# A change to a kernel

A Trainium2 kernel in raw Bass. Each change is traced through the code before it is run; then its result is given, and at the end why.

## The inputs

From the reference program:

~~~python
kernel_name = 'mk_adaln_ffn_d4_seqx_r8_fb1cd3'
~~~

The reference program's inputs, by name, type and shape:

~~~text
x: float32 [4, 256, 256]
fside_BxSxS_0: float32 [4, 256, 256]
cond_512: float32 [4, 64]
L0_cond_w: float32 [256]
L0_cond_u: float32 [256]
L0_ffn_w_gate: float32 [1024, 256]
L0_ffn_w_up: float32 [1024, 256]
L0_ffn_w_down: float32 [256, 1024]
L1_cond_w: float32 [256]
L1_cond_u: float32 [256]
L1_ffn_rw1: float32 [256, 128]
L1_ffn_rw2: float32 [128, 8]
L1_ffn_w1: float32 [8, 256, 1024]
L1_ffn_b1: float32 [8, 1024]
L1_ffn_w2: float32 [8, 1024, 256]
L1_ffn_b2: float32 [8, 256]
L2_cond_w: float32 [256]
L2_cond_u: float32 [256]
L2_ffn_wq_gate: int32 [704, 256]
L2_ffn_s_gate: float32 [704]
L2_ffn_wq_up: int32 [704, 256]
L2_ffn_s_up: float32 [704]
L2_ffn_wq_down: int32 [256, 704]
L2_ffn_s_down: float32 [256]
L3_cond_w: float32 [256]
L3_cond_u: float32 [256]
L3_ffn_ln_w: float32 [256]
L3_ffn_ln_b: float32 [256]
L3_ffn_W1: float32 [1024, 256]
L3_ffn_b1: float32 [1024]
L3_ffn_W2: float32 [256, 1024]
L3_ffn_b2: float32 [256]
~~~

## The kernel

This version passes the check below. Parts that the changes do not touch are left out, as marked.

~~~python
from contextlib import ExitStack
import concourse.bass as bass
from concourse import mybir
P = 128
ALU = mybir.AluOpType
ACT = mybir.ActivationFunctionType
F32 = mybir.dt.float32
BF16 = mybir.dt.bfloat16
I32 = mybir.dt.int32
U32 = mybir.dt.uint32
AX = mybir.AxisListType
MAGIC = 1.5 * 2.0 ** 23
def bass_adaln_ffn_stack(nc: bass.Bass, A, out: bass.AP):
    B, S, C = A["x_bsc"].shape[0], 256, 256
    NT = B * S
    T = NT // P
    KC = C // P
    L = 4
    H0 = 1024
    HC0 = H0 // P
    E = A["moe_w1"].shape[0]
    HI = A["moe_w1"].shape[2]
    IC = HI // P
    HC2 = A["q_gateT"].shape[1] // P
    HQ = HC2 * P
    H3 = 1024
    HC3 = H3 // P
    NB = C // 32
    RING = 3
    TILES = (2 * NT + E) // P + E
    with ExitStack() as ctx:
        def sb(name, shape, dt=F32):
            return ctx.enter_context(nc.sbuf_tensor(name, shape, dt))
# ... lines 34 to 36 left out
        v = sb("v", [P, KC, NT])
        ek = sb("ek", [P, KC, NT])
# ... lines 39 to 51 stand in the diff
        small = sb("small", [P, 1200])
        wu = sb("wu", [P, 2, L, KC])
        ew = sb("ew", [P, L, KC])
        cond = sb("cond", [P, B, A["cond"].shape[1]])
# ... lines 56 to 61 stand in the diff
        ps = [ctx.enter_context(nc.psum_tensor(f"bank{i}", [P, 512], F32)) for i in range(8)]
        wgu = big[:, 0:4096].rearrange("p (m k h) -> p m k h", m=2, k=KC)
        wd = big[:, 4096:6144].rearrange("p (c n) -> p c n", c=HC0)
# ... lines 65 to 68 left out
        q2 = [big[:, 14336:14848].bitcast(BF16), yT[:, 0, 0:512].bitcast(BF16)]
        q2T = [w.bitcast(BF16).rearrange("p (c t) -> p c t", c=HC0) for w in (big[:, 14848:15360], yT[:, 1, 512:1024])]
# ... lines 71 to 79 stand in the diff
        EW = B1_AT + HI
        hT = yT[:].rearrange("p k t -> p (k t)")[:, 0:HI].rearrange("p (c t) -> p c t", c=IC)
# ... lines 82 to 108 stand in the diff
        ss = small[:, 0:8]
        amax = small[:, 8:16]
        r_ = small[:, 16:24]
# ... lines 112 to 119 left out
        cb = sb("cb", [2 * E, C])
# ... lines 121 to 132 left out
        top = small[:, 576:592].rearrange("p (k t) -> p k t", k=2)
# ... lines 134 to 150 left out
        ex3 = small[:, 864:1120].rearrange("p (k n) -> p k n", k=4)
# ... lines 152 to 157 left out
        sgu = small[:, 848:860].rearrange("p (m c) -> p m c", m=2)
        st3 = small[:, 1120:1168].rearrange("p (t s) -> p t s", t=T)
        mv3 = small[:, 1168:1184].rearrange("p (t s) -> p t s", t=T)
        pexp = small[:, 1184:1192]
        hrT = db
        NAMES = """zeroed zero_fill ld_v ld_small ld_w ld_w3 ld_cb r1_tr y1_ready y1_tr cum_ready pos_ready
# ... lines 164 to 168 left out
            silu_ready z_ready sq2 amax2 rms2_in rms2_pow scale2 q2_magic q2_ready q2_tr q2T_ready
# ... lines 170 to 177 stand in the diff
        ld_yr = [sem(f"ld_yr_{i}") for i in range(T)]
# ... lines 179 to 190 stand in the diff
                dve.wait_ge(yg_stored[j % 2], 16 * (j // 2))
            ve.tensor_copy(yo[:, j % 2], ps[7][:, 0:C]).then_inc(s["yo_ready"], 1)
        def add_down(dve, ve, i):
# ... lines 194 to 205 stand in the diff
                bank = ps[b][:].bitcast(BF16)
                for j in range(8):
                    if b < 2:
                        src = w3q[:, 0, j * C + b * P:j * C + (b + 1) * P]
                    else:
                        c, k = 4 * (b - 2) + j // 2, j % 2
# ... lines 212 to 230 stand in the diff
            sp.dma_start(cond[:], A["cond"].unsqueeze(0).to_broadcast([P, B, A["cond"].shape[1]])).then_inc(s["ld_small"], 16)
            sp.dma_start(wu[:], A["wu_cols"]).then_inc(s["ld_small"], 16)
            sp.dma_start(sgu, A["s_gu"]).then_inc(s["ld_small"], 16)
            sp.dma_start(yT[:], A["xT"].rearrange("(k p) t -> p k t", p=P)).then_inc(s["ld_xt"], 16)
            for m, n in enumerate(("gateT", "upT")):
                sp.dma_start(wgu[:, m], A[n].rearrange("(k p) h -> p k h", p=P)).then_inc(s["ld_wgu"], 16)
            sp.dma_start(wd, A["downT"].rearrange("(c p) n -> p c n", p=P)).then_inc(s["ld_wd"], 16)
            sp.dma_start(x[:], A["x_bsc"].rearrange("b (s p) c -> p (b s) c", p=P)).then_inc(s["ld_x"], 16)
            sp.dma_start(rw1[:], A["rw1"].rearrange("(k p) n -> p k n", p=P)).then_inc(s["ld_router"], 16)
            sp.dma_start(rw2[:], A["rw2"]).then_inc(s["ld_router"], 16)
            sp.dma_start(cb[E:2 * E, :], A["moe_b2"]).then_inc(s["ld_b2"], 16)
# ... lines 242 to 245 left out
            for e in range(E):
                if e == RING:
                    sp.wait_ge(s["table_ready"], 1)
                if e >= RING:
                    last = sp.value_load(table[0:1, 2 * TILES + e - RING:2 * TILES + e - RING + 1], min_val=1, max_val=TILES)
                    sp.wait_ge(s["ps2_ready"], last)
                at = (e % RING) * EW
                sp.dma_start(big[:, at:at + W2_AT].rearrange("p (k i) -> p k i", k=KC),
                             A["moe_w1"][e].rearrange("(k p) i -> p k i", p=P)).then_inc(s["ld_w"], 16)
                sp.dma_start(big[:, at + W2_AT:at + B1_AT].rearrange("p (c n) -> p c n", c=IC),
# ... lines 256 to 274 stand in the diff
                sp.dma_start(out_v[:, i], x[:, i]).then_inc(s["stored"], 16)
            sp.wait_ge(s["stored"], 16 * T)
        @block.gpsimd
        def _(pool):
            gp = nc.gpsimd
            steps = [0]
            def link(ins):
                steps[0] += 1
                ins.then_inc(s["pool_step"], 1)
                pool.wait_ge(s["pool_step"], steps[0])
# ... lines 285 to 324 left out
            def power(i, src_sem, n, dst, src, dst_sem):
                pool.wait_ge(src_sem, n)
                gp.tensor_tensor(dst, src, pexp[:, 0:dst.shape[1]], ALU.pow).then_inc(dst_sem, 1)
# ... lines 328 to 350 left out
            for n in range(5, 2 * L):
# ... lines 352 to 357 stand in the diff
                half = ex_w[m][:, 1].unsqueeze(2).to_broadcast([P, 64, 32])
                link(gp.tensor_tensor(w3v, w3v, half, ALU.add))
                gp.tensor_tensor(w3q[:, m].rearrange("p (n j) -> p n j", j=32), w3v, half, ALU.subtract).then_inc(s["w3q"], 1)
            for b in range(2):
                pool.wait_ge(yg_stored[b], 16 * (TILES // 2))
            pool.wait_ge(s["crow_ready"], 1)
            pool.wait_ge(s["ratio_ready"], 2 * L)
            gp.indirect_dma_start(out=cb[0:E, :], out_offset=None, in_=YG,
                                  in_offset=bass.IndirectOffsetOnAxis(ap=crow_i[0:E, :], axis=0)).then_inc(s["ld_cb"], 16)
            for i in range(T):
                for k in range(2):
# ... lines 369 to 375 stand in the diff
            steps = [0]
            def link(ins):
                steps[0] += 1
                ins.then_inc(s["act_step"], 1)
                act.wait_ge(s["act_step"], steps[0])
            act.wait_ge(s["ld_small"], 48)
            link(sc.activation(ew[:], wu[:, 0], ACT.Exp))
            sc.activation(ew[:], ew[:], ACT.Exp, scale=-1.0).then_inc(s["ew_ready"], 1)
            act.wait_ge(s["tf_sum"], 1)
            sc.activation(tf[:, 1], tf[:, 0], ACT.Exp).then_inc(s["tf_ready"], 1)
# ... lines 386 to 399 left out
            for m in range(3):
                src = wgu[:, m] if m < 2 else wd
                dst = wgu_t[:, m] if m < 2 else wd_t
# ... lines 403 to 409 left out
            for m in range(3):
# ... lines 411 to 413 left out
                dst = wgu_t[:, m] if m < 2 else wd_t
# ... lines 415 to 477 left out
            def copy_xT(j):
# ... lines 479 to 481 left out
                sc.activation(ygT[:, j % 2].rearrange("p k t -> p (k t)"), ps[0][:, 0:C], ACT.Copy).then_inc(s["xt_copy"], 1)
            def store_yo(j):
                act.wait_ge(s["yo_ready"], j + 1)
                act.dma_start(YG[j * P:(j + 1) * P, :], yo[:, j % 2]).then_inc(yg_stored[j % 2], 16)
# ... lines 486 to 492 stand in the diff
                    act.wait_ge(s["hb_ready"], 2 * j + h + 1)
                    sc.activation(h1[:, h * 512:(h + 1) * 512], h1[:, h * 512:(h + 1) * 512], ACT.Gelu).then_inc(s["h1_ready"], 1)
# ... lines 495 to 497 left out
                    store_yo(j - 1)
# ... lines 499 to 529 stand in the diff
            steps = [0]
            def link(ins):
                steps[0] += 1
                ins.then_inc(s["dve_step"], 1)
                dve.wait_ge(s["dve_step"], steps[0])
# ... lines 535 to 627 left out
            for i in range(T):
                dve.wait_ge(s["stat_sq"], 2 * (i // 2) + 2)
                ve.tensor_reduce(amax[:, i:i + 1], ps[i // 2][:, (i % 2) * C:(i % 2 + 1) * C], AX.X, ALU.max,
                                 apply_absolute_value=True).then_inc(s["stat_max"], 1)
# ... lines 632 to 652 left out
            for q in range(T // 2 + 1):
                c = slice(2 * q, 2 * q + 2)
                if q < T // 2:
# ... lines 656 to 661 left out
                    for i in (2 * q, 2 * q + 1):
                        dve.wait_ge(s["z_ready"], 2 * i + 2)
                        ve.tensor_reduce(amax[:, i:i + 1], z[:, i % 4], AX.X, ALU.max,
                                         apply_absolute_value=True).then_inc(s["amax2"], 1)
# ... lines 666 to 757 left out
            def block_scales(n=64, ex3=ex3):
                link(ve.tensor_scalar(ex3[:, 0, 0:n].bitcast(I32), ex3[:, 0, 0:n].bitcast(I32), 0x7F800000, None, ALU.bitwise_and))
                link(ve.tensor_scalar(ex3[:, 0, 0:n], ex3[:, 0, 0:n], 2.0 ** -120, None, ALU.max))
                ve.tensor_scalar(ex3[:, 1, 0:n], ex3[:, 0, 0:n], MAGIC / 64.0, None, ALU.mult)
                return ve.tensor_scalar(ex3[:, 2, 0:n], ex3[:, 0, 0:n], 127.0 / 64.0, None, ALU.mult)
# ... lines 763 to 766 left out
            for j in range(TILES):
# ... lines 768 to 774 left out
                elif 19 <= j < 23:
                    m = (j - 19) // 2
                    w3v = w3nat[m].rearrange("p (n j) -> p n j", j=32)
                    if j == 19:
                        dve.wait_ge(s["ld_w3"], 32)
                    if j % 2:
                        link(ve.tensor_reduce(ex_w[m][:, 0], w3v, AX.X, ALU.max, apply_absolute_value=True))
                        link(block_scales(64, ex_w[m]))
# ... lines 783 to 866 stand in the diff
            pe.wait_ge(s["wabs"], 1)
            pe.wait_ge(s["consts"], 1)
            te.matmul(ps[7][:, 0:3], onesf[:], wsum, start=True, stop=True).then_inc(s["wabs_sum"], 1)
# ... lines 870 to 895 left out
            for q in range(T // 2 + 1):
# ... lines 897 to 899 left out
                if q >= 1:
# ... lines 901 to 908 left out
                    for i in (2 * q - 2, 2 * q - 1):
# ... lines 910 to 912 left out
# ... lines 913 to 924 stand in the diff
                        ins = te.transpose(ps[bank + i // 2][:, (i % 2) * C + k * P:(i % 2) * C + (k + 1) * P],
                                           ratio[:, l % 2, k, tile_cols(i)], identf[:])
                    if i % 2:
                        ins.then_inc(dst_sem, 1)
            pe.wait_ge(s["ratio_ready"], 4)
# ... lines 930 to 999 left out
            down_tile(TILES - 1, before)
            transpose_w3(pe, te)
# ... lines 1002 to 1059 stand in the diff
    from concourse.bass_utils import run_bass_kernel_spmd as run
    a = {k: np.asarray(w) for k, w in inputs.items()}
    B, S, C = a["x"].shape
# ... lines 1063 to 1066 left out
    hq = -(-a["L2_ffn_s_gate"].shape[0] // 128) * 128
# ... lines 1068 to 1096 left out
    A = {n[3:]: nc.dram_tensor(n, w.shape, mybir.dt.from_np(w.dtype), kind="ExternalInput").ap()
# ... lines 1098 to 1102 left out
~~~

## The check

Each version is built for the chip and then run in the instruction-level simulator with its race detector on. The run must end, and the outputs must be finite and agree with the reference within bounds. A version can fail by a data race, a semaphore race, a deadlock, NaN or inf, wrong values, a read of memory that it has not written, or a refusal by the build. The simulator fills memory that was never written with NaN and refuses most reads of bytes that still belong to an earlier tile. The race detector takes semaphore waits and drains, with what follows from them, as order. Queue order serves between TensorE's matmuls and transposes, except in the row-tile case below; on another engine it does not order a compute instruction's write after an earlier compute instruction's read, whatever the distance. It also counts as data races, when nothing orders them, two engines on one PSUM bank and 32-partition quadrant, reads included; two matmuls from different row tiles of one tiling mode into one bank and quadrant; and two Pool instructions in which different Q7 cores both read or both write the same 16 partitions, the cores being counted from each operand's start partition. A wait on an engine's compute instruction covers its earlier compute instructions. Most reads of SBUF or PSUM bytes last written under another tensor's name are refused, padding included.

## Change 1, to the kernel above

~~~diff
--- before.py
+++ after.py
@@ -39,13 +39,10 @@
         ekv = sb("ekv", [P, KC, NT])
         g = sb("g", [P, 2, KC, NT])
         y1 = sb("y1", [P, T, C])
-        nf = sb("nf", [P, NT])
-        nb = sb("nb", [P, NT])
-        df = sb("df", [P, NT])
-        db = sb("db", [P, NT])
-        gv = sb("gv", [P, NT])
-        decay = sb("decay", [P, NT + 1])
-        template = sb("template", [P, NT + 1])
+        scr = sb("scr", [P, 7360])
+        nf, nb, df, db, gv = (scr[:, i * NT:(i + 1) * NT] for i in range(5))
+        decay = scr[:, 5 * NT:6 * NT + 1]
+        template = scr[:, 6 * NT + 8:7 * NT + 9]
         ratio = sb("ratio", [P, 2, KC, NT])
         yT = sb("yT", [P, KC, NT])
         big = sb("big", [P, 16384])
@@ -56,6 +53,7 @@
         tf = sb("tf", [P, 4, B])
         identf = sb("identf", [P, P])
         identb = sb("identb", [P, P], BF16)
+        pick = sb("pick", [P, P], BF16)
         onesf = sb("onesf", [P, P])
         magic = sb("magic", [P, 2])
         w3T = sb("w3T", [P, 2, KC * H3], BF16)
@@ -71,9 +69,9 @@
         q0 = yT[:, 0].bitcast(BF16).rearrange("p (t c) -> p t c", t=T)
         squares = yT[:, 1, 0:512].bitcast(BF16)
         POOL_SUMS = (2, 3, 5, 6, 7)
-        gvs = [big[:, 15360:16384] if n == 1 else gv[:] for n in range(2 * L)]
+        gvs = [big[:, 15360:16384] if n == 1 else gv for n in range(2 * L)]
         inv_at = lambda n: yT[:, 0] if n == 4 else inv0[n % 2]
-        den = [df[:], nf[:]]
+        den = [df, nf]
         inv0 = [y1[:, 4 * k:4 * k + 4].rearrange("p t c -> p (t c)") for k in range(2)]
         silu0 = big[:, 15360:16384].rearrange("p (b n) -> p b n", b=2)
         W2_AT, B1_AT = KC * HI, KC * HI + IC * C
@@ -82,27 +80,29 @@
         h1 = yT[:].rearrange("p k t -> p (k t)")[:, HI:2 * HI]
         gcT = big[0:2 * E, RING * EW:RING * EW + NT]
         yr = [y1[:], g[:, 0].rearrange("p k (a c) -> p (k a) c", c=C)]
-        qgu = big[:, 0:2 * KC * HQ].rearrange("p (m k h) -> p m k h", m=2, k=KC)
-        qd = big[:, 3072:3072 + HC2 * C].rearrange("p (c n) -> p c n", c=HC2)
-        h2T = big[:, 4608:4608 + HC2 * NT].rearrange("p (c t) -> p c t", c=HC2)
-        silu2 = big[:, 10752:11776].rearrange("p (b n) -> p b n", b=2)
-        sdrow = big[:, 11776:12032]
-        lnw = big[:, 12032:12288]
-        lnb = big[:, 12288:12544]
-        b1row = big[0:1, 12544:13568]
-        b2row = big[0:1, 13568:13824]
-        y3 = big[:, 0:2048].rearrange("p (t c) -> p t c", t=T)
-        xh = big[:, 2048:4096].rearrange("p (t c) -> p t c", t=T)
-        res = big[:, 4096:5120].bitcast(BF16).rearrange("p (t c) -> p t c", t=T)
-        hb = big[:, 5120:6144].bitcast(BF16).rearrange("p (t c) -> p t c", t=T)
-        hq = big[:, 6144:7168].bitcast(BF16).rearrange("p (t c) -> p t c", t=T)
-        hqT = big[:, 7168:8192].bitcast(BF16).rearrange("p (k t) -> p k t", k=KC)
-        a3 = big[:, 8192:9216].bitcast(BF16).rearrange("p (b n) -> p b n", b=2)
-        gl3 = big[:, 9216:10240].bitcast(BF16).rearrange("p (b n) -> p b n", b=2)
-        m3 = df
-        q3 = big[:, 10240:10752].bitcast(BF16)
-        q3T = big[:, 10752:11776].bitcast(BF16).rearrange("p (b c t) -> p b c t", b=2, c=HC3)
-        o3 = big[:, 13824:14080]
+        qgu = scr[:, 0:3072].rearrange("p (m k h) -> p m k h", m=2, k=KC)
+        qd = scr[:, 3072:4608].rearrange("p (c n) -> p c n", c=HC2)
+        sdrow = scr[:, 4608:4864]
+        lnw = scr[:, 4864:5120]
+        brf = scr[:, 5120:6400]
+        lnb = scr[:, 6400:6656]
+        br = scr[:, 6656:7296].bitcast(BF16)
+        G = T // 2
+        h2T = [big[:, 1536 * j:1536 * (j + 1)].rearrange("p (c t) -> p c t", c=HC2) for j in range(2)]
+        silu2 = [big[:, 3072 + 256 * j:3328 + 256 * j] for j in range(3)]
+        y3 = [big[:, 3840 + 512 * j:4352 + 512 * j] for j in range(2)]
+        res = big[:, 4864:5888].bitcast(BF16).rearrange("p (t c) -> p t c", t=T)
+        xh = big[:, 5888:6400].rearrange("p (t c) -> p t c", t=2)
+        hb = big[:, 6400:6656].bitcast(BF16).rearrange("p (t c) -> p t c", t=2)
+        hq = [big[:, 6656 + 256 * j:6912 + 256 * j].bitcast(BF16).rearrange("p (t c) -> p t c", t=2) for j in range(2)]
+        hqT = [big[:, 7168 + 256 * j:7424 + 256 * j].bitcast(BF16).rearrange("p (k t) -> p k t", k=KC) for j in range(2)]
+        a3 = [big[:, 7680 + 512 * j:8192 + 512 * j].bitcast(BF16) for j in range(2)]
+        gl3 = [big[:, 8704 + 512 * j:9216 + 512 * j].bitcast(BF16) for j in range(2)]
+        m3 = big[:, 9728:10752]
+        q3 = [big[:, 10752 + 512 * j:11264 + 512 * j].bitcast(BF16) for j in range(2)]
+        q3T = [big[:, 11776 + 512 * j:12288 + 512 * j].bitcast(BF16).rearrange("p (c t) -> p c t", c=HC3) for j in range(2)]
+        ob = [big[:, 12800 + 128 * j:12928 + 128 * j].bitcast(BF16) for j in range(2)]
+        ob2 = big[:, 13056:13184].bitcast(BF16)
         w3nat = [ek[:].rearrange("p k t -> p (k t)"), ekv[:].rearrange("p k t -> p (k t)")]
         w3q = v[:].rearrange("p k t -> p (k t)").bitcast(BF16).rearrange("p (m n) -> p m n", m=2)
         r3t = g[:, 1].rearrange("p k t -> p (k t)").rearrange("p (t c) -> p t c", t=T)
@@ -170,8 +170,8 @@
             down_ready x_l0 xt_tr sig1 yT_ready rh_ready rh_gelu logits lg_shift lg_exp masks_ready counts
             gate_ready gcT_tr gcT_ready ps1_ready ps2_ready x_l1 bias_ready l1_done clamped2 w3amax w3exp
             w3q w3t w3_copy l2_int xt2_tr sig2 y2T_ready gu2_ready silu2_ready h2_ready down2 x_l2 scaled2
-            r3_tr r3_copy sig3 y3_ready var3 pow3 ln3 hq3 hq3_tr hq3T u3_ready a3_ready g3_ready q3_ready
-            q3_add q3_addin q3_tr q3T_ready d3_ready o3_ready x_done stored""".split()
+            r3_tr r3_copy sig3 y3_ready var3 pow3 hq3 hq3_tr hq3T u3_ready a3_ready g3_ready q3_ready
+            q3_tr q3T_ready d3_ready ob_ready x_done stored w3_copy2 r3_copy2 bias_added l3_rows br_ready""".split()
         s = {n: sem(n) for n in NAMES}
         ld_xg = [sem(f"ld_xg_{i}") for i in range(3)]
         yg_stored = [sem(f"yg_stored_{i}") for i in range(2)]
@@ -179,12 +179,6 @@
         block = ctx.enter_context(nc.Block())
         def tile_cols(i):
             return slice(i * P, (i + 1) * P)
-        def copy_q3T(act, sc, i):
-            act.wait_ge(s["q3_tr"], i + 1)
-            if i >= 2:
-                act.wait_ge(s["d3_ready"], i - 1)
-            sc.activation(q3T[:, i % 2], ps[4 + i % 2][:].bitcast(BF16).rearrange("p (c t) -> p c t", c=HC3),
-                          ACT.Copy).then_inc(s["q3T_ready"], 1)
         def copy_yo(dve, ve, j):
             dve.wait_ge(s["ps2_ready"], j + 1)
             if j >= 2:
@@ -194,12 +188,6 @@
             dve.wait_ge(s["down_ready"], i + 1)
             ve.scalar_tensor_tensor(x[:, i], ps[2 + i % 2][:, 0:C], fx[:, 1, i:i + 1], x[:, i],
                                     ALU.mult, ALU.add).then_inc(s["x_l0"], 1)
-        def finish_tile(dve, ve, link, i):
-            dve.wait_ge(s["d3_ready"], i + 1)
-            ob = o3.bitcast(BF16)
-            link(ve.tensor_copy(ob[:, 0:C], ps[6 + i % 2][:, 0:C]))
-            link(ve.tensor_tensor(ob[:, C:2 * C], ob[:, 0:C], res[:, i], ALU.add))
-            ve.tensor_tensor(x[:, i], x[:, i], ob[:, C:2 * C], ALU.add).then_inc(s["x_done"], 1)
         def transpose_w3(pe, te):
             pe.wait_ge(s["w3q"], 2)
             for b in range(4):
@@ -212,19 +200,6 @@
                         src = w3q[:, 1, k * H3 + c * P:k * H3 + (c + 1) * P]
                     ins = te.transpose(bank[:, j * P:(j + 1) * P], src, identb[:])
                 ins.then_inc(s["w3t"], 1)
-        def down3(pe, te, i):
-            pe.wait_ge(s["q3_ready"], i + 1)
-            if i >= 2:
-                pe.wait_ge(s["q3T_ready"], i - 1)
-            for c in range(HC3):
-                ins = te.transpose(ps[4 + i % 2][:].bitcast(BF16)[:, c * P:(c + 1) * P], q3[:, c * P:(c + 1) * P], identb[:])
-            ins.then_inc(s["q3_tr"], 1)
-            pe.wait_ge(s["q3T_ready"], i + 1)
-            if i >= 2:
-                pe.wait_ge(s["x_done"], i - 1)
-            for c in range(HC3):
-                te.matmul(ps[6 + i % 2][:, 0:C], q3T[:, i % 2, c], w3T[:, 1, c * C:(c + 1) * C], start=(c == 0), stop=False)
-            te.matmul(ps[6 + i % 2][:, 0:C], onesf[0:1, :], b2row, start=False, stop=True).then_inc(s["d3_ready"], 1)
         @block.sync
         def _(sp):
             sp.dma_start(v[:], A["kT"].rearrange("(k p) t -> p k t", p=P)).then_inc(s["ld_v"], 16)
@@ -256,19 +231,6 @@
                              A["moe_w2"][e].rearrange("(c p) n -> p c n", p=P)).then_inc(s["ld_w"], 16)
                 sp.dma_start(big[:, at + B1_AT:at + EW], A["moe_b1"][e:e + 1].to_broadcast([P, HI])).then_inc(s["ld_w"], 16)
                 sp.wait_ge(s["ld_w"], 48 * (e + 1))
-            sp.wait_ge(s["ratio_ready"], 2 * L)
-            sp.dma_start(w3nat[0].rearrange("p (c k) -> p c k", c=HC3),
-                         A["w3a"].rearrange("(c p) k -> p c k", p=P)).then_inc(s["ld_w3"], 16)
-            sp.dma_start(w3nat[1].rearrange("p (c k) -> p c k", c=KC),
-                         A["w3b"].rearrange("(c p) k -> p c k", p=P)).then_inc(s["ld_w3"], 16)
-            sp.wait_ge(s["ps2_ready"], TILES)
-            for m, n in enumerate(("q_gateT", "q_upT")):
-                sp.dma_start(qgu[:, m].bitcast(I32), A[n].rearrange("(k p) h -> p k h", p=P)).then_inc(s["ld_l2"], 16)
-            sp.dma_start(qd.bitcast(I32), A["q_downT"].rearrange("(c p) n -> p c n", p=P)).then_inc(s["ld_l2"], 16)
-            for dst, n in ((sdrow, "s_down"), (lnw, "ln_w"), (lnb, "ln_b")):
-                sp.dma_start(dst, A[n].unsqueeze(0).to_broadcast([P, C])).then_inc(s["ld_l3rows"], 16)
-            sp.dma_start(b1row, A["b3a"].unsqueeze(0)).then_inc(s["ld_l3rows"], 16)
-            sp.dma_start(b2row, A["b3b"].unsqueeze(0)).then_inc(s["ld_l3rows"], 16)
             out_v = out.rearrange("b (s p) c -> p (b s) c", p=P)
             for i in range(T):
                 sp.wait_ge(s["x_done"], i + 1)
@@ -352,6 +314,15 @@
                 make_g(n)
                 sum_den(n)
                 sum_num(n)
+            link(gp.memset(pick[:], 0.0))
+            for row in (0, 64, 96):
+                gp.memset(pick[row:row + 1, :], 1.0)
+            pool.wait_ge(s["ld_l3rows"], 16 * 5)
+            link(gp.tensor_copy(br, brf))
+            link(gp.tensor_tensor(brf[64:P], brf[64:P], br[64:P], ALU.subtract))
+            link(gp.tensor_copy(br[64:P], brf[64:P]))
+            link(gp.tensor_tensor(brf[96:P], brf[96:P], br[96:P], ALU.subtract))
+            gp.tensor_copy(br[96:P], brf[96:P]).then_inc(s["br_ready"], 1)
             for m in range(2):
                 pool.wait_ge(s["w3exp"], m + 1)
                 w3v = w3nat[m].rearrange("p (n j) -> p n j", j=32)
@@ -369,7 +340,8 @@
                     gp.indirect_dma_start(out=yr[k][:, i], out_offset=None, in_=YG,
                                           in_offset=bass.IndirectOffsetOnAxis(ap=posi[:, k, i:i + 1], axis=0))\
                       .then_inc(ld_yr[i], 16)
-            power(0, s["var3"], 1, r_, ss, s["pow3"])
+            for p in range(G):
+                power(p, s["var3"], p + 1, r_[:, 2 * p:2 * p + 2], ss[:, 2 * p:2 * p + 2], s["pow3"])
         @block.scalar
         def _(act):
             sc = nc.scalar
@@ -486,7 +458,26 @@
             for j in range(3):
                 load_xg(j)
             copy_xT(0)
+            def load_w3():
+                act.wait_ge(s["ratio_ready"], 2 * L)
+                act.dma_start(w3nat[0].rearrange("p (c k) -> p c k", c=HC3),
+                              A["w3a"].rearrange("(c p) k -> p c k", p=P)).then_inc(s["ld_w3"], 16)
+                act.dma_start(w3nat[1].rearrange("p (c k) -> p c k", c=KC),
+                              A["w3b"].rearrange("(c p) k -> p c k", p=P)).then_inc(s["ld_w3"], 16)
+            def load_l2():
+                for m, n in enumerate(("q_gateT", "q_upT")):
+                    act.dma_start(qgu[:, m].bitcast(I32), A[n].rearrange("(k p) h -> p k h", p=P)).then_inc(s["ld_l2"], 16)
+                act.dma_start(qd.bitcast(I32), A["q_downT"].rearrange("(c p) n -> p c n", p=P)).then_inc(s["ld_l2"], 16)
+            def load_rows():
+                for dst, n in ((sdrow, "s_down"), (lnw, "ln_w"), (lnb, "ln_b"), (brf[:, 0:H3], "b3a"), (brf[:, H3:H3 + C], "b3b")):
+                    act.dma_start(dst, A[n].unsqueeze(0).to_broadcast([P, A[n].shape[0]])).then_inc(s["ld_l3rows"], 16)
             for j in range(TILES):
+                if j == 18:
+                    load_w3()
+                elif j == 19:
+                    load_rows()
+                elif j == 20:
+                    load_l2()
                 if j + 1 < TILES:
                     copy_xT(j + 1)
                 for h in range(2):
@@ -499,31 +490,83 @@
                 act.wait_ge(s["hT_tr"], 2 * j + 1)
                 sc.activation(hT[:, 0:4], ps[5][:].rearrange("p (c t) -> p c t", c=4), ACT.Copy).then_inc(s["hT_copy"], 1)
             store_yo(TILES - 1)
-            for n in range(4):
-                act.wait_ge(s["xt2_tr"], n + 1)
-                sc.activation(yT[:, n % 2, (n // 2) * 512:(n // 2 + 1) * 512], ps[(4, 5, 0, 1)[n]][:], ACT.Sigmoid).then_inc(s["sig2"], 1)
-            for n in range(2 * HC2):
-                c = n % HC2
+            for b in range(2, 4):
+                act.wait_ge(s["w3t"], b + 1)
+                sc.activation(w3T[:, 1, (b - 2) * 1024:(b - 1) * 1024], ps[b][:].bitcast(BF16), ACT.Copy).then_inc(s["w3_copy2"], 1)
+            for b in range(2, 4):
+                act.wait_ge(s["r3_tr"], b + 1)
+                sc.activation(r3t[:, 2 * b:2 * b + 2].rearrange("p t c -> p (t c)"), ps[4 + b][:], ACT.Copy).then_inc(s["r3_copy2"], 1)
+            def sigmoid_l2(p):
+                act.wait_ge(s["xt2_tr"], p + 1)
+                sc.activation(yT[:, :, 256 * p:256 * (p + 1)], ps[7 * p % 3][:].rearrange("p (k t) -> p k t", k=KC),
+                              ACT.Sigmoid).then_inc(s["sig2"], 1)
+            def sigmoid_l3(p):
+                act.wait_ge(s["x_l2"], p + 1)
+                if p >= 2:
+                    act.wait_ge(s["y3_ready"], p - 1)
+                sc.activation(y3[p % 2], x[:, 2 * p:2 * p + 2].rearrange("p t c -> p (t c)"), ACT.Sigmoid).then_inc(s["sig3"], 1)
+            def silu_l2(p, c):
+                n = HC2 * p + c
                 act.wait_ge(s["gu2_ready"], n + 1)
-                if n >= 2:
-                    act.wait_ge(s["h2_ready"], n - 1)
-                sc.activation(silu2[:, n % 2], ps[4 + 2 * (n % 2)][:], ACT.Silu,
+                if n >= 3:
+                    act.wait_ge(s["h2_ready"], n - 2)
+                sc.activation(silu2[n % 3], ps[(7 * p + 1 + c) % 3][:, 0:256], ACT.Silu,
                               scale=sgu[:, 0, c:c + 1]).then_inc(s["silu2_ready"], 1)
-            for i in range(T):
-                act.wait_ge(s["x_l2"], i + 1)
-                sc.activation(y3[:, i], x[:, i], ACT.Sigmoid).then_inc(s["sig3"], 1)
-            for i in range(T):
+            def copy_hqT(p):
+                act.wait_ge(s["hq3_tr"], p + 1)
+                sc.activation(hqT[p % 2], ps[6][:].bitcast(BF16)[:, 0:512].rearrange("p (k t) -> p k t", k=KC),
+                              ACT.Copy).then_inc(s["hq3T"], 1)
+            def gelu_l3(i):
                 for h in range(2):
                     n = 2 * i + h
                     act.wait_ge(s["u3_ready"], n + 1)
-                    link(sc.activation(a3[:, i % 2, h * 512:(h + 1) * 512], ps[n % 4][:], ACT.Copy))
-                    if h == 0 and i >= 2:
-                        act.wait_ge(s["q3_ready"], i - 1)
-                    sc.activation(gl3[:, i % 2, h * 512:(h + 1) * 512], a3[:, i % 2, h * 512:(h + 1) * 512],
-                                  ACT.Gelu_apprx_tanh).then_inc(s["g3_ready"], 1)
-                if i >= 1:
-                    copy_q3T(act, sc, i - 1)
-            copy_q3T(act, sc, T - 1)
+                    ins = sc.activation(a3[i % 2][:, h * 512:(h + 1) * 512], ps[4 + h][:], ACT.Copy)
+                    ins.then_inc(s["a3_ready"], 1)
+                act.wait_ge(s["a3_ready"], 2 * i + 2)
+                if i >= 2:
+                    act.wait_ge(s["q3_ready"], i - 1)
+                sc.activation(gl3[i % 2], a3[i % 2], ACT.Gelu_apprx_tanh).then_inc(s["g3_ready"], 1)
+            def copy_q3T(i):
+                act.wait_ge(s["q3_tr"], i + 1)
+                if i >= 2:
+                    act.wait_ge(s["d3_ready"], i - 1)
+                sc.activation(q3T[i % 2], ps[6][:].bitcast(BF16).rearrange("p (c t) -> p c t", c=HC3),
+                              ACT.Copy).then_inc(s["q3T_ready"], 1)
+            def copy_ob(i):
+                act.wait_ge(s["d3_ready"], i + 1)
+                if i >= 2:
+                    act.wait_ge(s["x_done"], i - 1)
+                sc.activation(ob[i % 2], ps[7][:, 0:C], ACT.Copy).then_inc(s["ob_ready"], 1)
+            sigmoid_l2(0)
+            for p in range(G + 2):
+                first, second = 2 * p - 4, 2 * p - 3
+                if 1 <= p <= G:
+                    sigmoid_l3(p - 1)
+                if p < G:
+                    silu_l2(p, 0)
+                if p >= 2:
+                    copy_q3T(first)
+                if p < G:
+                    silu_l2(p, 1)
+                if p >= 2:
+                    copy_ob(first)
+                if p < G:
+                    silu_l2(p, 2)
+                    silu_l2(p, 3)
+                if p >= 2:
+                    copy_q3T(second)
+                if p < G:
+                    silu_l2(p, 4)
+                if p >= 2:
+                    copy_ob(second)
+                if p < G:
+                    silu_l2(p, 5)
+                if 1 <= p <= G:
+                    copy_hqT(p - 1)
+                    gelu_l3(2 * p - 2)
+                    gelu_l3(2 * p - 1)
+                if p + 1 < G:
+                    sigmoid_l2(p + 1)
         @block.vector
         def _(dve):
             ve = nc.vector
@@ -783,84 +826,140 @@
                     else:
                         ve.tensor_tensor(w3v, w3v, ex_w[m][:, 2].unsqueeze(2).to_broadcast([P, 64, 32]),
                                          ALU.min).then_inc(s["w3exp"], 1)
+                elif j == 23:
+                    dve.wait_ge(s["ld_l2"], 48)
+                    ve.tensor_scalar(qgu, qgu.bitcast(I32), 128.0, None, ALU.subtract)
+                    dve.wait_ge(s["ld_l3rows"], 16 * 5)
+                    ve.scalar_tensor_tensor(qd, qd.bitcast(I32), 128.0, sdrow.unsqueeze(1).to_broadcast([P, HC2, C]),
+                                            ALU.subtract, ALU.mult).then_inc(s["l2_int"], 1)
                 if j >= 1:
                     copy_yo(dve, ve, j - 1)
                 dve.wait_ge(s["hT_tr"], 2 * j + 2)
                 ve.tensor_copy(hT[:, 4:8], ps[6][:].rearrange("p (c t) -> p c t", c=4)).then_inc(s["hT_copy2"], 1)
             copy_yo(dve, ve, TILES - 1)
-            for b in range(4):
+            for b in range(2):
                 dve.wait_ge(s["w3t"], b + 1)
-                ve.tensor_copy(w3T[:, b // 2, (b % 2) * 1024:(b % 2 + 1) * 1024], ps[b][:].bitcast(BF16)).then_inc(s["w3_copy"], 1)
-            for b in range(T // 2):
+                ve.tensor_copy(w3T[:, 0, b * 1024:(b + 1) * 1024], ps[b][:].bitcast(BF16)).then_inc(s["w3_copy"], 1)
+            for b in range(2):
                 dve.wait_ge(s["r3_tr"], b + 1)
                 ve.tensor_copy(r3t[:, 2 * b:2 * b + 2].rearrange("p t c -> p (t c)"), ps[4 + b][:]).then_inc(s["r3_copy"], 1)
-            dve.wait_ge(s["ld_l2"], 48)
-            ve.tensor_scalar(qgu, qgu.bitcast(I32), 128.0, None, ALU.subtract)
-            ve.tensor_scalar(qd, qd.bitcast(I32), 128.0, None, ALU.subtract).then_inc(s["l2_int"], 1)
-            for i in range(T):
-                dve.wait_ge(ld_yr[i], 32)
-                for k in range(2):
-                    link(ve.scalar_tensor_tensor(x[:, i], yr[k][:, i], top[:, k, i:i + 1], x[:, i], ALU.mult, ALU.add))
-                dve.wait_ge(s["bias_ready"], i + 1)
-                ve.tensor_tensor(x[:, i], x[:, i], ps[i % 4][:, 0:C], ALU.add).then_inc(s["l1_done"], 1)
-            for n in range(4):
-                dve.wait_ge(s["sig2"], n + 1)
-                c = slice((n // 2) * 512, (n // 2 + 1) * 512)
-                ve.tensor_tensor(yT[:, n % 2, c], yT[:, n % 2, c], ratio[:, 0, n % 2, c], ALU.mult).then_inc(s["y2T_ready"], 1)
-            for n in range(2 * HC2):
-                c, h = n % HC2, n // HC2
+            def pair(w, p):
+                return w[:, 2 * p:2 * p + 2].rearrange("p t c -> p (t c)")
+            for p in range(G):
+                dve.wait_ge(s["bias_ready"], p + 1)
+                ve.tensor_tensor(pair(x, p), pair(x, p), ps[p][:], ALU.add).then_inc(s["bias_added"], 1)
+            def combine(p):
+                for i in (2 * p, 2 * p + 1):
+                    dve.wait_ge(ld_yr[i], 32)
+                    dve.wait_ge(s["bias_added"], p + 1)
+                    link(ve.scalar_tensor_tensor(x[:, i], yr[0][:, i], top[:, 0, i:i + 1], x[:, i], ALU.mult, ALU.add))
+                    ve.scalar_tensor_tensor(x[:, i], yr[1][:, i], top[:, 1, i:i + 1], x[:, i], ALU.mult, ALU.add).then_inc(s["l1_done"], 1)
+            def scale_y2T(p):
+                dve.wait_ge(s["sig2"], p + 1)
+                c = slice(256 * p, 256 * (p + 1))
+                ve.tensor_tensor(yT[:, :, c], yT[:, :, c], ratio[:, 0, :, c], ALU.mult).then_inc(s["y2T_ready"], 1)
+            def gate_l2(p, c):
+                n = HC2 * p + c
                 dve.wait_ge(s["silu2_ready"], n + 1)
-                ve.scalar_tensor_tensor(h2T[:, c, h * 512:(h + 1) * 512], ps[5 + 2 * (n % 2)][:], sgu[:, 1, c:c + 1],
-                                        silu2[:, n % 2], ALU.mult, ALU.mult).then_inc(s["h2_ready"], 1)
-            dve.wait_ge(s["ld_l3rows"], 16 * 5)
-            for i in range(T):
-                dve.wait_ge(s["down2"], i + 1)
-                t = nf[:, (i % 2) * C:(i % 2 + 1) * C]
-                link(ve.tensor_tensor(t, ps[i % 2][:, 0:C], sdrow, ALU.mult))
-                ve.tensor_tensor(x[:, i], x[:, i], t, ALU.add).then_inc(s["x_l2"], 1)
-            dve.wait_ge(s["r3_copy"], 4)
-            for i in range(T):
-                dve.wait_ge(s["sig3"], i + 1)
-                ve.tensor_tensor(res[:, i], y3[:, i], r3t[:, i], ALU.mult).then_inc(s["y3_ready"], 1)
-            for i in range(T):
-                dve.wait_ge(s["y3_ready"], i + 1)
-                link(ve.bn_stats(st3[:, i], res[:, i]))
-                ins = ve.bn_aggr(mv3[:, i], st3[:, i])
-            link(ins)
-            ve.tensor_scalar(ss, mv3[:, :, 1], 1e-5, None, ALU.add).then_inc(s["var3"], 1)
-            dve.wait_ge(s["pow3"], 1)
-            for i in range(T):
-                ins = ve.tensor_scalar(xh[:, i], res[:, i], mv3[:, i, 0:1], r_[:, i:i + 1], ALU.subtract, ALU.mult)
-            link(ins)
-            link(ve.tensor_tensor(xh, xh, lnw.unsqueeze(1).to_broadcast([P, T, C]), ALU.mult))
-            link(ve.tensor_tensor(hb, xh, lnb.unsqueeze(1).to_broadcast([P, T, C]), ALU.add))
-            hb3 = hb.rearrange("p t (n j) -> p (t n) j", j=32)
-            xh3 = xh.rearrange("p t (n j) -> p (t n) j", j=32)
-            link(ve.tensor_reduce(ex3[:, 0], hb3, AX.X, ALU.max, apply_absolute_value=True))
-            link(block_scales())
-            link(ve.tensor_tensor(hb3, hb3, ex3[:, 2].unsqueeze(2).to_broadcast([P, 64, 32]), ALU.min))
-            link(ve.tensor_tensor(xh3, hb3, ex3[:, 1].unsqueeze(2).to_broadcast([P, 64, 32]), ALU.add))
-            ve.tensor_tensor(hq.rearrange("p t (n j) -> p (t n) j", j=32), xh3,
-                             ex3[:, 1].unsqueeze(2).to_broadcast([P, 64, 32]), ALU.subtract).then_inc(s["hq3"], 1)
-            for q in range(2):
-                dve.wait_ge(s["hq3_tr"], q + 1)
-                ve.tensor_copy(hqT[:, :, q * 512:(q + 1) * 512],
-                               ps[6 + q][:].bitcast(BF16).rearrange("p (k t) -> p k t", k=KC)).then_inc(s["hq3T"], 1)
-            for i in range(T):
-                dve.wait_ge(s["g3_ready"], 2 * i + 2)
-                g3 = gl3[:, i % 2].rearrange("p (n j) -> p n j", j=32)
-                mm = m3.rearrange("p (n j) -> p n j", j=32)
+                if p >= 2:
+                    dve.wait_ge(s["down2"], p - 1)
+                ve.scalar_tensor_tensor(h2T[p % 2][:, c], ps[(7 * p + 1 + c) % 3][:, 256:512], sgu[:, 1, c:c + 1],
+                                        silu2[n % 3], ALU.mult, ALU.mult).then_inc(s["h2_ready"], 1)
+            def add_l2(p):
+                dve.wait_ge(s["down2"], p + 1)
+                dve.wait_ge(s["l1_done"], 2 * p + 2)
+                ve.tensor_tensor(pair(x, p), pair(x, p), ps[3][:], ALU.add).then_inc(s["x_l2"], 1)
+            def norm_stats(p):
+                dve.wait_ge(s["sig3"], p + 1)
+                dve.wait_ge(s["r3_copy"], 2)
+                dve.wait_ge(s["r3_copy2"], 2)
+                ve.tensor_tensor(pair(res, p), y3[p % 2], pair(r3t, p), ALU.mult).then_inc(s["y3_ready"], 1)
+                dve.wait_ge(s["y3_ready"], p + 1)
+                for i in (2 * p, 2 * p + 1):
+                    ins = ve.bn_stats(st3[:, i], res[:, i])
+                link(ins)
+                for i in (2 * p, 2 * p + 1):
+                    ins = ve.bn_aggr(mv3[:, i], st3[:, i])
+                link(ins)
+                ve.tensor_scalar(ss[:, 2 * p:2 * p + 2], mv3[:, 2 * p:2 * p + 2, 1], 1e-5, None, ALU.add).then_inc(s["var3"], 1)
+            def norm_apply(p):
+                for t in range(2):
+                    ins = ve.scalar_tensor_tensor(xh[:, t], res[:, 2 * p + t], mv3[:, 2 * p + t, 0:1], lnw, ALU.subtract, ALU.mult)
+                link(ins)
+                dve.wait_ge(s["pow3"], p + 1)
+                for t in range(2):
+                    ins = ve.scalar_tensor_tensor(hb[:, t], xh[:, t], r_[:, 2 * p + t:2 * p + t + 1], lnb, ALU.mult, ALU.add)
+                link(ins)
+            def norm_quant(p):
+                hb3 = hb.rearrange("p t (n j) -> p (t n) j", j=32)
+                xh3 = xh.rearrange("p t (n j) -> p (t n) j", j=32)
+                link(ve.tensor_reduce(ex3[:, 0, 0:16], hb3, AX.X, ALU.max, apply_absolute_value=True))
+                link(block_scales(16))
+                link(ve.tensor_tensor(hb3, hb3, ex3[:, 2, 0:16].unsqueeze(2).to_broadcast([P, 16, 32]), ALU.min))
+                link(ve.tensor_tensor(xh3, hb3, ex3[:, 1, 0:16].unsqueeze(2).to_broadcast([P, 16, 32]), ALU.add))
+                if p >= 2:
+                    dve.wait_ge(s["hq3_tr"], p - 1)
+                ve.tensor_tensor(hq[p % 2].rearrange("p t (n j) -> p (t n) j", j=32), xh3,
+                                 ex3[:, 1, 0:16].unsqueeze(2).to_broadcast([P, 16, 32]), ALU.subtract).then_inc(s["hq3"], 1)
+                dve.wait_ge(s["hq3"], p + 1)
+            def gelu_scales(i):
+                dve.wait_ge(s["g3_ready"], i + 1)
+                g3 = gl3[i % 2].rearrange("p (n j) -> p n j", j=32)
                 link(ve.tensor_reduce(ex3[:, 0, 0:32], g3, AX.X, ALU.max, apply_absolute_value=True))
                 link(block_scales(32))
+            def gelu_quant(i):
+                g3 = gl3[i % 2].rearrange("p (n j) -> p n j", j=32)
+                mm = m3.rearrange("p (n j) -> p n j", j=32)
                 link(ve.tensor_tensor(g3, g3, ex3[:, 2, 0:32].unsqueeze(2).to_broadcast([P, 32, 32]), ALU.min))
                 link(ve.tensor_tensor(mm, g3, ex3[:, 1, 0:32].unsqueeze(2).to_broadcast([P, 32, 32]), ALU.add))
-                if i >= 1:
-                    dve.wait_ge(s["q3_tr"], i)
-                ve.tensor_tensor(q3.rearrange("p (n j) -> p n j", j=32), mm,
+                if i >= 2:
+                    dve.wait_ge(s["q3_tr"], i - 1)
+                ve.tensor_tensor(q3[i % 2].rearrange("p (n j) -> p n j", j=32), mm,
                                  ex3[:, 1, 0:32].unsqueeze(2).to_broadcast([P, 32, 32]), ALU.subtract).then_inc(s["q3_ready"], 1)
-                if i >= 1:
-                    finish_tile(dve, ve, link, i - 1)
-            finish_tile(dve, ve, link, T - 1)
+                dve.wait_ge(s["q3_ready"], i + 1)
+            def finish_tile(i):
+                dve.wait_ge(s["ob_ready"], i + 1)
+                link(ve.tensor_tensor(ob2, ob[i % 2], res[:, i], ALU.add))
+                ve.tensor_tensor(x[:, i], x[:, i], ob2, ALU.add).then_inc(s["x_done"], 1)
+                dve.wait_ge(s["x_done"], i + 1)
+            combine(0)
+            scale_y2T(0)
+            for p in range(G + 2):
+                if 1 <= p <= G:
+                    add_l2(p - 1)
+                if 2 <= p <= G + 1:
+                    gelu_scales(2 * p - 3)
+                if p < G:
+                    gate_l2(p, 0)
+                if 2 <= p <= G + 1:
+                    gelu_quant(2 * p - 3)
+                if p < G:
+                    gate_l2(p, 1)
+                if 1 <= p <= G:
+                    norm_stats(p - 1)
+                if p + 1 < G:
+                    combine(p + 1)
+                if 1 <= p <= G:
+                    norm_apply(p - 1)
+                if p < G:
+                    gate_l2(p, 2)
+                if 1 <= p <= G:
+                    norm_quant(p - 1)
+                if p < G:
+                    gate_l2(p, 3)
+                if p >= 2:
+                    finish_tile(2 * p - 4)
+                if p < G:
+                    gate_l2(p, 4)
+                    gate_l2(p, 5)
+                if p >= 2:
+                    finish_tile(2 * p - 3)
+                if 1 <= p <= G:
+                    gelu_scales(2 * p - 2)
+                if p + 1 < G:
+                    scale_y2T(p + 1)
+                if 1 <= p <= G:
+                    gelu_quant(2 * p - 2)
         @block.tensor
         def _(pe):
             te = nc.tensor
@@ -913,12 +1012,6 @@
                         for c in range(HC0):
                             ins = te.matmul(ps[2 + i % 2][:, 0:C], q2T[i % 2][:, c], wd_t[:, c], start=(c == 0), stop=(c == HC0 - 1))
                         ins.then_inc(s["down_ready"], 1)
-            def transpose_x(h):
-                pe.wait_ge(s["l1_done"], 4 * h + 4)
-                for k in range(KC):
-                    for i in range(4):
-                        ins = te.transpose(ps[4 - 4 * h + k][:, i * P:(i + 1) * P], x[:, 4 * h + i, k * P:(k + 1) * P], identf[:])
-                    ins.then_inc(s["xt2_tr"], 1)
             def ratio_to_tokens(l, bank, dst_sem):
                 for i in range(T):
                     for k in range(KC):
@@ -1002,58 +1095,115 @@
             pe.wait_ge(s["ratio_ready"], 2 * L)
             pe.wait_ge(s["yo_ready"], TILES)
             ratio_to_tokens(3, 4, s["r3_tr"])
-            pe.wait_ge(s["w3_copy"], 4)
+            pe.wait_ge(s["w3_copy"], 2)
+            pe.wait_ge(s["w3_copy2"], 2)
             pe.wait_ge(s["ld_b2"], 16)
             pe.wait_ge(s["ld_cb"], 16)
             for i in range(T):
-                if i >= 4:
-                    pe.wait_ge(s["l1_done"], i - 3)
-                te.matmul(ps[i % 4][:, 0:C], gcT[:, tile_cols(i)], cb[:], start=True, stop=True).then_inc(s["bias_ready"], 1)
-            transpose_x(0)
-            pe.wait_ge(s["l2_int"], 1)
-            for n in range(2 * HC2):
-                c, h = n % HC2, n // HC2
-                if n == 2:
-                    transpose_x(1)
-                pe.wait_ge(s["y2T_ready"], KC * (h + 1))
+                ins = te.matmul(ps[i // 2][:, (i % 2) * C:(i % 2 + 1) * C], gcT[:, tile_cols(i)], cb[:], start=True, stop=True)
+                if i % 2:
+                    ins.then_inc(s["bias_ready"], 1)
+            def x_to_channels(p):
+                pe.wait_ge(s["l1_done"], 2 * p + 2)
+                if p == 0:
+                    pe.wait_ge(s["bias_added"], G)
+                else:
+                    pe.wait_ge(s["h2_ready"], HC2 * p - 2)
+                for k in range(KC):
+                    for t in range(2):
+                        ins = te.transpose(ps[7 * p % 3][:, k * 256 + t * P:k * 256 + (t + 1) * P],
+                                           x[:, 2 * p + t, k * P:(k + 1) * P], identf[:])
+                ins.then_inc(s["xt2_tr"], 1)
+            def gate_up_l2(p, c):
+                n = HC2 * p + c
+                if c == 0:
+                    pe.wait_ge(s["y2T_ready"], p + 1)
                 if n >= 2:
-                    pe.wait_ge(s["h2_ready"], n - 1)
+                    pe.wait_ge(s["h2_ready"], n - 2 if c > 1 else n - 1 if c == 1 else n)
                 for m in range(2):
                     for k in range(KC):
-                        ins = te.matmul(ps[4 + 2 * (n % 2) + m][:], qgu[:, m, k, c * P:(c + 1) * P],
-                                        yT[:, k, h * 512:(h + 1) * 512], start=(k == 0), stop=(k == KC - 1))
+                        ins = te.matmul(ps[(7 * p + 1 + c) % 3][:, m * 256:(m + 1) * 256], qgu[:, m, k, c * P:(c + 1) * P],
+                                        yT[:, k, 256 * p:256 * (p + 1)], start=(k == 0), stop=(k == KC - 1))
                 ins.then_inc(s["gu2_ready"], 1)
-            pe.wait_ge(s["h2_ready"], 2 * HC2)
-            for i in range(T):
-                if i >= 2:
-                    pe.wait_ge(s["x_l2"], i - 1)
-                for c in range(HC2):
-                    ins = te.matmul(ps[i % 2][:, 0:C], h2T[:, c, tile_cols(i)], qd[:, c], start=(c == 0), stop=(c == HC2 - 1))
+            def down_l2(p):
+                pe.wait_ge(s["h2_ready"], HC2 * (p + 1))
+                if p >= 1:
+                    pe.wait_ge(s["x_l2"], p)
+                for t in range(2):
+                    for c in range(HC2):
+                        ins = te.matmul(ps[3][:, t * C:(t + 1) * C], h2T[p % 2][:, c, t * P:(t + 1) * P], qd[:, c],
+                                        start=(c == 0), stop=(c == HC2 - 1))
                 ins.then_inc(s["down2"], 1)
-            pe.wait_ge(s["hq3"], 1)
-            pe.wait_ge(s["r3_copy"], 4)
-            for q in range(2):
-                for i in range(4):
+            def norm_to_channels(p):
+                pe.wait_ge(s["hq3"], p + 1)
+                if p >= 1:
+                    pe.wait_ge(s["q3T_ready"], 2 * p)
+                else:
+                    pe.wait_ge(s["r3_copy"], 2)
+                    pe.wait_ge(s["r3_copy2"], 2)
+                for k in range(KC):
+                    for t in range(2):
+                        ins = te.transpose(ps[6][:].bitcast(BF16)[:, k * 256 + t * P:k * 256 + (t + 1) * P],
+                                           hq[p % 2][:, t, k * P:(k + 1) * P], identb[:])
+                ins.then_inc(s["hq3_tr"], 1)
+            def up_l3(i):
+                pe.wait_ge(s["hq3T"], i // 2 + 1)
+                for h in range(2):
+                    if i >= 1:
+                        pe.wait_ge(s["a3_ready"], 2 * i - 1 + h)
+                    elif h == 0:
+                        pe.wait_ge(s["br_ready"], 1)
                     for k in range(KC):
-                        ins = te.transpose(ps[6 + q][:].bitcast(BF16)[:, k * 512 + i * P:k * 512 + (i + 1) * P],
-                                           hq[:, 4 * q + i, k * P:(k + 1) * P], identb[:])
-                ins.then_inc(s["hq3_tr"], 1)
-            pe.wait_ge(s["hq3T"], 2)
-            pe.wait_ge(s["w3_copy"], 4)
-            pe.wait_ge(s["ld_l3rows"], 16 * 5)
-            for i in range(T + 1):
-                if i < T:
-                    for h in range(2):
-                        n = 2 * i + h
-                        if n >= 4:
-                            pe.wait_ge(s["g3_ready"], n - 3)
-                        hs = slice(h * 512, (h + 1) * 512)
-                        for k in range(KC):
-                            te.matmul(ps[n % 4][:], hqT[:, k, tile_cols(i)], w3T[:, 0, k * H3 + h * 512:k * H3 + (h + 1) * 512],
-                                      start=(k == 0), stop=False)
-                        te.matmul(ps[n % 4][:], onesf[0:1, :], b1row[:, hs], start=False, stop=True).then_inc(s["u3_ready"], 1)
+                        te.matmul(ps[4 + h][:], hqT[i // 2 % 2][:, k, (i % 2) * P:(i % 2 + 1) * P],
+                                  w3T[:, 0, k * H3 + h * 512:k * H3 + (h + 1) * 512], start=(k == 0), stop=False)
+                    te.matmul(ps[4 + h][:], pick[:], br[:, h * 512:(h + 1) * 512], start=False, stop=True).then_inc(s["u3_ready"], 1)
+            def turn_l3(i):
+                pe.wait_ge(s["q3_ready"], i + 1)
+                if i % 2 == 0:
+                    pe.wait_ge(s["hq3T"], i // 2 + 1)
+                else:
+                    pe.wait_ge(s["q3T_ready"], i)
+                for c in range(HC3):
+                    ins = te.transpose(ps[6][:].bitcast(BF16)[:, c * P:(c + 1) * P], q3[i % 2][:, c * P:(c + 1) * P], identb[:])
+                ins.then_inc(s["q3_tr"], 1)
+            def down_l3(i):
+                pe.wait_ge(s["q3T_ready"], i + 1)
                 if i >= 1:
-                    down3(pe, te, i - 1)
+                    pe.wait_ge(s["ob_ready"], i)
+                for c in range(HC3):
+                    te.matmul(ps[7][:, 0:C], q3T[i % 2][:, c], w3T[:, 1, c * C:(c + 1) * C], start=(c == 0), stop=False)
+                te.matmul(ps[7][:, 0:C], pick[:], br[:, H3:H3 + C], start=False, stop=True).then_inc(s["d3_ready"], 1)
+            x_to_channels(0)
+            pe.wait_ge(s["l2_int"], 1)
+            for p in range(G + 2):
+                if p < G:
+                    gate_up_l2(p, 0)
+                if p >= 2:
+                    turn_l3(2 * p - 4)
+                if p < G:
+                    gate_up_l2(p, 1)
+                if p >= 2:
+                    down_l3(2 * p - 4)
+                if p < G:
+                    gate_up_l2(p, 2)
+                    gate_up_l2(p, 3)
+                if p >= 2:
+                    turn_l3(2 * p - 3)
+                if p < G:
+                    gate_up_l2(p, 4)
+                if p >= 2:
+                    down_l3(2 * p - 3)
+                if p < G:
+                    gate_up_l2(p, 5)
+                if 1 <= p <= G:
+                    norm_to_channels(p - 1)
+                    up_l3(2 * p - 2)
+                if p + 1 < G:
+                    x_to_channels(p + 1)
+                if 1 <= p <= G:
+                    up_l3(2 * p - 1)
+                if p < G:
+                    down_l2(p)
 def kernel(**inputs):
     import numpy as np
     import concourse.bacc as bacc
~~~

### Trace

1. Hunks in order.
- H1: `nf..template` become views of one `scr` [P, 7360].
- H2: new `pick` bf16 [P, P].
- H3: `gv`, `df`, `nf` used as views.
- H4: `qgu, qd, sdrow, lnw, lnb` move into `scr`, with new `brf` and `br`; most of the L2/L3 buffers in `big` are now rings.
- H5: semaphores added: `w3_copy2 r3_copy2 bias_added br_ready ob_ready l3_rows`.
- H6 to H8: old `copy_q3T`, `finish_tile`, `down3` removed.
- H9: SP loses the w3, l2 and row loads, with its waits on `ratio_ready` and `ps2_ready`.
- H10: Pool fills `pick` and splits `brf` into `br`.
- H11: `power` runs per pair.
- H12: ACT issues the loads at j = 18, 19, 20.
- H13 to H16: ACT, DVE and PE tails become a pipeline over p, on banks 0 to 7.

2. Constants and space. `st3` has 48 words over T, `ss` 8, so T = 8, NT = 1024, G = 4; HC2 = 6 (`qd` 1536 = 6·256). `template` ends at 7177, `br` at 7296, both under 7360. The old seven tensors held 7170 words, so `scr` adds 760 B and `pick` 256 B per partition. The total cannot be formed, lines 34 to 36 being left out. `ob2` ends at 13184, inside `big`.

3. Loads into `scr`. Do they overwrite scan scratch still in use? `load_w3` at j = 18 waits `ratio_ready >= 2L` on ACT before `load_rows` (j = 19) and `load_l2` (j = 20) are issued. The code that reads `nf..template` and raises `ratio_ready` is left out. Pool's `sum_num` calls precede its new block. The same wait guarded the `ek`/`ekv` overwrite before. `hrT = db` belongs to the router, ahead of the expert loop. All bytes are written under the one name `scr`. ACT blocking at j = 18 needs DVE to raise `ratio_ready` 8 before its j = 19 wait on `ld_w3`, which the old SP path needed as well. No fault shows in the printed lines.

4. `pick`. `link(gp.memset(pick[:], 0.0))` orders the zero fill. Then come three unlinked memsets:
- `pick[0:1]`, `pick[64:65]`, `pick[96:97]`, each one partition.
- The check counts cores from each operand's start partition, so each uses core 0, on partition groups 0-15, 64-79, 96-111. The groups are disjoint, so no pair writes the same 16 partitions.
- Against the zero fill (cores 0, 4, 6 on those groups) the link gives order.
- PE reads `pick` after `br_ready`, raised by a later Pool instruction, which covers the earlier ones.

5. The `br` split. After `ld_l3rows >= 80`, every step is linked, so read-after-write is ordered. `brf[64:P]` has all operands starting at 64; `brf[96:P]` all at 96. Row 0 holds the bf16 high part, row 64 the middle, row 96 the low part; `pick` sums these three rows for every output partition. DVE at j = 23 reads `sdrow` (4608:4864) and writes `qgu`/`qd` (0:4608), apart from Pool's 5120:7296. The bias stays near fp32 accuracy.

6. Does Pool's new wait close a cycle? It needs ACT at j = 19, which needs `ratio_ready` 8, produced after Pool's earlier sums. Pool then waits on `w3exp`, from DVE j = 20 and 22. The chain is acyclic.

7. Banks at the start of the tail. PE writes ps0-3 (w3 transposes), ps4-7 (`ratio_to_tokens(3, 4, ...)`). DVE copies ps0, 1, 4, 5; ACT copies ps2, 3, 6, 7. The bias matmuls into ps0-3 wait `w3_copy` 2 and `w3_copy2` 2. `bias_ready` p+1 fires after both halves of bank p; both matmuls use start=True with no accumulation, so the data of the first half survive. `x_to_channels(0)` waits `bias_added` 4, which also covers ps3 for `down_l2(0)`. `norm_to_channels(0)` waits both r3 copies, covering ps4 to ps7.

8. DVE's bias adds and `x`. They write `pair(x, p)` after `bias_ready`; `combine` waits `bias_added` p+1 and `ld_yr[i]` 32. The second op of tile i is unlinked, and the next tile touches another `x[:, i]`. `add_l2` waits `l1_done` 2p+2 and `down2`, which follows PE's transpose of the pair.

9. Banks 0-2 rotation. For p: x bank p%3; chunk c uses (p+1+c)%3.
- p = 0: sigmoid reads ps0; chunks use 1, 2, 0, 1, 2, 0. c = 2 on ps0 follows `y2T_ready` 1, hence `sig2`. c = 3 (n = 3) waits `h2_ready` 1, the reader of c = 0 on ps1. c = 5 waits 3, the reader of c = 2.
- `x_to_channels(1)` writes ps1, last used by c = 3 (n = 3), needing `h2_ready` 4; it waits 6−2 = 4.
- p = 1: c = 0 on ps2, last used n = 4, waits 6; c = 1 on ps0, last n = 5, waits 7−1 = 6.
- p = 3: x bank 0, last used by p = 2, c = 3 (bank 6%3 = 0, n = 15), needing 16; it waits 16.
ACT's silu and DVE's gate share a bank, but DVE waits `silu2_ready` n+1.

10. Bank 6. Order on PE: norm(0), turn(0), turn(1), norm(1), turn(2), turn(3), norm(2). norm(1) at p = 2 waits `q3T_ready` 2, the copy of turn(1). turn(0) waits `hq3T` 1; turn(2) waits `hq3T` 2; turn(1) waits `q3T_ready` 1. Each write follows its bank's last read. `copy_hqT(2)` rewrites `hqT[0]`, read by up(0), up(1), which precede norm(2) on PE, so `hq3_tr` 3 covers them.

11. Banks 4, 5, 7, 3. up(i, h) waits `a3_ready` 2i−1+h, the copy of the same bank. `down_l3(i)` waits `ob_ready` i. `down_l2(p)` waits `x_l2` p.

12. Same-engine write after read. ACT `a3[i%2]` is rewritten at i = 2 after the Gelu of i = 0 read it. Is there order? The copy waits `u3_ready` 5; PE's up(2) follows turn(0), which waited `q3_ready` 1, following `g3_ready` 1. Closed by that chain. `gl3` waits `q3_ready` i−1. On DVE, `ex3` is shared: `norm_quant` and `gelu_quant` end with self-waits, and each scales/quant pair has no other `ex3` user between. `xh`, `hb` are rewritten after the `hq3` self-wait; `ob2` after the `x_done` self-wait. `ss` pairs are disjoint. `scale_y2T(p+1)` and `sigmoid_l2` use column blocks of their own.

13. `x` overwrite in `finish_tile(i)`: ACT's `sigmoid_l3` read precedes it through `sig3`. `res` is read after `y3_ready` self-wait.

14. Deadlock, p = 1. DVE `add_l2(0)` needs down_l2(0), which needs `h2_ready` 6, all from p = 0. ACT sigmoid_l3(0), silus, then `copy_hqT(0)`; PE's norm(0) needs `hq3` 1, issued by DVE before gate 3. DVE `gelu_scales(0)` needs up(0); `scale_y2T(2)` needs `sigmoid_l2(2)`, which ACT issues after `gelu_l3(1)`, needing up(1); up(1) follows `x_to_channels(2)`, needing `l1_done` 6 and `h2_ready` 10, both earlier on DVE. At p = 2, `gelu_l3(3)` waits `q3_ready` 2, raised early in DVE's p = 2. `finish_tile(0)` needs down_l3(0), issued before gate_up 2. At p = 5, turn(7) needs `gelu_quant(7)`, run first on DVE. No cycle appears.

15. `big` and `yT` reuse. `h2T` writes follow `bias_ready`, hence all expert matmuls on PE; `gcT` at 3·EW = 15360 is untouched. DVE's own reads of expert bias precede `ps2_ready`. `sigmoid_l2(0)` overwrites `hT`, read by matmuls that precede `xt2_tr`.

16. Values. Folding `sdrow` into `qd` and reordering the layer norm alter fp32 rounding only.

17. Forecast. No printed line yields a fault. The riskiest new access is the early DMA into `scr`, closed by `act.wait_ge(s["ratio_ready"], 2 * L)` as far as the printed code reaches; the next is the Pool work on `pick` and `br`. A pass is expected, with a data race as the main residual risk.

Verdict before the run: it passes the check (chance of passing: 66 in 100).

### Result

The version failed with a data race.

~~~text
RaceCondition: Serialization hazard (Pool instruction with Q7 core 0 writing SBUF partitions 64-79 then Pool instruction with Q7 core 4 writing SBUF partitions 64-79): the earlier instruction is Pool instruction #83 and engine Pool is only synchronized with Pool instructions through #81 when the current instruction issues; two Q7 cores both reading, or both writing, the same 16 SBUF partitions at the same time can corrupt data and hang the Pool engine (seen on trn2 hardware). Make the Pool engine wait for the earlier instruction's completion before it issues the current one.
Earlier instruction:
I-339 :  PL Memset out=[dt.bfloat16@pick_set+8192:[[128, 1], [1, 128]]] mode=Const constant=16256 
Current instruction:
I-342 :  PL TensorCopy wait:S[ld_l3rows]>=80 out=[dt.bfloat16@scr_set+13312:[[14720, 128], [1, 1280]]] in=[dt.float32@scr_set+5120:[[7360, 128], [1, 1280]]]  update:S[pool_step]++1
~~~

## Trying a fix

The earlier instruction, Pool #83, is `gp.memset(pick[row:row + 1, :], 1.0)` at row 64: offset 8192 is 64 rows of 128. Its cores count from partition 64, so core 0 writes 64-79. The current one, `gp.tensor_copy(br, brf)`, starts at partition 0, so core 4 writes 64-79. Pool is synchronized only through #81, the linked zero fill; `ld_l3rows` orders nothing on Pool. Step 4 compared the memsets only with one another and with the fill. The added loop lacks links. Row 96 has the same hazard, cores 0 and 6.

The last `gp.tensor_copy(br[96:P], brf[96:P])` repeats the slip: its cores 0 and 1 write 96-127, then the unsplit `w3v` add uses cores 6 and 7. Both places need completion waits before the start partition changes.

~~~diff
--- before.py
+++ after.py
@@ -317,5 +317,5 @@
             link(gp.memset(pick[:], 0.0))
             for row in (0, 64, 96):
-                gp.memset(pick[row:row + 1, :], 1.0)
+                link(gp.memset(pick[row:row + 1, :], 1.0))
             pool.wait_ge(s["ld_l3rows"], 16 * 5)
             link(gp.tensor_copy(br, brf))
@@ -324,4 +324,5 @@
             link(gp.tensor_tensor(brf[96:P], brf[96:P], br[96:P], ALU.subtract))
             gp.tensor_copy(br[96:P], brf[96:P]).then_inc(s["br_ready"], 1)
+            pool.wait_ge(s["br_ready"], 1)
             for m in range(2):
                 pool.wait_ge(s["w3exp"], m + 1)
~~~

Each one-row memset now completes before the next Pool instruction, and `br_ready` 1 closes the last copy before the full-width add. `link` keeps its own count, so three more steps shift no printed wait; `br_ready` has one increment, and Pool waits on its own work, so no cycle arises. No memory is added. The remaining risk is a second fault in the pipelined tail, or in the left-out readers of `scr`, that the early stop hid. Chance of passing: 80 in 100.

The patched version passed the check.

The run confirms that the two hunks together clear the message; the patched version was not run on a chip. The patch cures the fault. At the first place a link on the row-96 fill alone would order all three fills before the copy, since a Pool wait covers earlier instructions, so the row-0 and row-64 links are not needed; no run tested that smaller patch. The `br_ready` wait mends the second printed place, but no run tested it alone.

## Why change 1 failed

The rule is the check's, repeated in the message: different Q7 cores may not both read or both write the same 16 partitions unordered, even in different tensors, here `pick` and `scr`. The message says this can corrupt data and hang Pool on trn2. The Trainium skill's GPSIMD Engine Reference confirms that consecutive Pool instructions are no barrier between cores. Before the change, the printed code had no one-row fills or split copies between `sum_num(n)` and the `w3v` add.

The trace in hindsight. Step 4 counted the cores correctly, but its "The groups are disjoint, so no pair writes the same 16 partitions" holds only among the fills. Step 5 began "After `ld_l3rows >= 80`, every step is linked", which does not order the first copy after the fills. The printed `link` increments and waits after its own instruction, and `ld_l3rows` counts DMAs only. Step 5's "every step is linked" is false for the last copy, which in the failing version has only `then_inc(s["br_ready"], 1)` and no Pool wait on it before the `w3v` add; the patched version adds one. Step 17's "No printed line yields a fault" falls with these.

To carry over. When a change adds Pool compute instructions, check each against the other Pool compute instructions before and after it that no wait covering the earlier one's completion separates from it, whatever tensors they touch. Count the cores from each operand's start partition; where different cores both read or both write the same 16 partitions, find a wait that covers the earlier instruction's completion before the later one issues.
